# A change to a kernel

A Trainium2 kernel in Tile. Each change is traced through the code before it is run; then its result is given, and at the end why.

## The inputs

The reference program's inputs, by name, type and shape:

~~~text
x: float32 [16, 128, 512]
ctx_512: float32 [16, 128, 128]
L0_ffn_gate_weight: float32 [32, 512]
L0_ffn_e_bias: float32 [32]
L0_ffn_w1: float32 [32, 256, 512]
L0_ffn_w2: float32 [32, 512, 256]
L0_ffn_w3: float32 [32, 256, 512]
L0_ffn_shared_w1: float32 [256, 512]
L0_ffn_shared_w2: float32 [512, 256]
L0_ffn_shared_w3: float32 [256, 512]
~~~

## The kernel

This version passes the check below. Parts that the changes do not touch are left out, as marked.

~~~python
from contextlib import ExitStack, nullcontext
import concourse.bass as bass
import concourse.tile as tile
from concourse import mybir
from concourse.bass import ts
from concourse.masks import make_identity
from concourse._compat import with_exitstack
F32 = mybir.dt.float32
F16 = mybir.dt.float16
I32 = mybir.dt.int32
AF = mybir.ActivationFunctionType
ALU = mybir.AluOpType
AX = mybir.AxisListType
PSUM = bass.MemoryType.PSUM
DRAM = bass.MemoryType.DRAM
P = 128
EPS = 1e-5
HD = 16
G = 4
NG = 8
TOPK_GROUP = 4
SCALING = 2.5
LOWEST = -3.4e38
TOPK = 8
NW = 3
ROOM = [704, 660, 640, 628, 616, 608, 604, 600, 596, 584, 580, 560, 544, 540, 540, 536]
ROOM += [528, 520, 512, 512, 508, 500, 496, 492, 488, 480, 480, 472, 464, 460, 448, 440]
CAPS = (
    [704, 672] + [640] * 3 + [608] * 6 + [576] + [544] * 6 + [512] * 7 + [480] * 5 + [448] * 2
)
ORDER = [18, 0, 11, 1, 29, 2, 3, 4]
ORDER += [r for k in range(6) for r in (5 + k, 12 + k)]
ORDER += [*range(19, 29), 30, 31]
BIG = 32768
WARM = 18
FILL = {-1: 4, 0: 3}
# ... lines 37 to 52 left out
):
    nc = tc.nc
    B, S, D = x.shape
    E, _, ND, I = w1.shape
    NI = I // P
    KV = D // HD // G
    NT = B
    NTB = NT // 4
    TB = 512
    GE = E // NG
    begins = [sum(CAPS[r] for r in ORDER[:k]) for k in range(E + 1)]
    begin_of = {r: begins[k] for k, r in enumerate(ORDER)}
    NS = begins[E] // P
    const = ctx.enter_context(tc.tile_pool(name="const", bufs=1))
    xpool = ctx.enter_context(tc.tile_pool(name="xp", bufs=1))
    xnp = ctx.enter_context(tc.tile_pool(name="xnp", bufs=3))
    dram = ctx.enter_context(tc.tile_pool(name="dram", bufs=1, space=DRAM))
    ident = const.tile([P, P], F32, name="ident")
    xs = [xpool.tile([P, D], F32, tag=f"x{b}", name=f"x{b}") for b in range(B)]
    xnT = [
        xpool.tile([P, ND, TB], F32, tag=f"xnT{k}", name=f"xnT{k}") for k in range(NTB)
    ]
    def layernorm_stats(b, mv):
        st = xnp.tile([P, 6], F32, tag="st", name="st")
        nc.vector.bn_stats(st, xs[b])
        nc.vector.bn_aggr(mv[:, b, :], st)
    def layernorm_rstd(mv, rstd, eng):
        n = mv.shape[1]
        ve = xnp.tile([P, B], F32, tag="ve", name="ve")[:, 0:n]
        eng.tensor_scalar(ve, mv[:, :, 1], EPS, None, ALU.add)
        r = xnp.tile([P, B], I32, tag="r", name="r")[:, 0:n]
# ... lines 84 to 87 left out
        h = xnp.tile([P, B], F32, tag="h", name="h")[:, 0:n]
# ... lines 89 to 99 left out
    def normalized_T(b, mv, rstd, dst, ps_tr):
        xn = xnp.tile([P, D], F32, tag="xn", name="xn")
        nc.vector.tensor_scalar(
            xn, xs[b], mv[:, b, 0:1], rstd[:, b : b + 1], ALU.subtract, ALU.mult
        )
        tr = ps_tr.tile([P, ND, P], F32, tag="tr", name="tr")
        for k in range(ND):
            nc.tensor.transpose(tr[:, k, :], xn[:, ts(k, P)], ident)
        nc.scalar.copy(dst, tr)
        return xn
    rc = ctx.enter_context(tc.tile_pool(name="rc", bufs=1))
    fp = ctx.enter_context(tc.tile_pool(name="fp", bufs=2))
    sap = ctx.enter_context(tc.tile_pool(name="sap", bufs=1))
    mv1 = const.tile([P, B, 2], F32, name="mv1")
    rstd1 = const.tile([P, B], F32, name="rstd1")
    mv2 = const.tile([P, B, 2], F32, name="mv2")
    rstd2 = const.tile([P, B], F32, name="rstd2")
    logits = const.tile([P, NT, E], F32, name="logits")
    gw = const.tile([P, ND, E], F32, name="gw")
    eb = const.tile([P, E], F32, name="eb")
    sup = const.tile([P, 2, ND, I], F32, name="sup")
    sdn = const.tile([P, NI, D], F32, name="sdn")
    rows = dram.tile([NT * P, D + E], F32, name="rows")
    not_small = const.tile([1, 1], I32, name="not_small")
    token = const.tile([P, NS], I32, name="token")
    owner = const.tile([P, E], F32, name="owner")
    owner2 = const.tile([P, E - 1], F32, name="owner2")
    order = const.tile([1, E], I32, name="order")
    limit = const.tile([P, E], F32, name="limit")
    more = const.tile([1, 1], I32, name="more")
    def first_rstd(first, n, eng=nc.vector):
        bs = slice(first, first + n)
        layernorm_rstd(mv1[:, bs, :], rstd1[:, bs], eng)
    def iota(shape, pattern, mult, dtype, name, base=0):
        i = ints.tile(shape, I32, tag="i", name="i")
        nc.gpsimd.iota(i, pattern, base=base, channel_multiplier=mult)
        f = rc.tile(shape, dtype, name=name)
        nc.gpsimd.tensor_copy(f, i)
        return f
    def fixed(shape, dtype, name, value):
        t = rc.tile(shape, dtype, name=name)
        nc.gpsimd.memset(t, value)
        return t
    SYNC = mybir.DependencyInfo(mybir.DependencyClass.Sync, mybir.DependencyReason.DATA)
    ORDERED = {
# ... lines 145 to 150 left out
    in_order.enter_context(tc.manual_schedule(engines=ORDERED))
    table = const.tile([P, 1], F32, name="table")
    nc.vector.memset(table, 0.0)
    wz = const.tile([P, P], F32, name="wz")
    nc.vector.memset(wz, 0.0)
    make_identity(nc, ident)
    ints = ctx.enter_context(tc.tile_pool(name="ints", bufs=2))
# ... lines 158 to 165 left out
    before = fixed([P, P], F16, "before", 0.0)
# ... lines 167 to 173 left out
    for i in range(1, NG):
        nc.gpsimd.memset(tri[:, i, 0:i], 1.0)
    def second_rstd(first, n, eng=nc.vector):
        bs = slice(first, first + n)
        layernorm_rstd(mv2[:, bs, :], rstd2[:, bs], eng)
    xn2 = {}
    def gate_rows(b, eng):
        xn = xnp.tile([P, D], F32, tag="xn", name="xn")
        eng.tensor_scalar(
            xn, xs[b], mv2[:, b, 0:1], rstd2[:, b : b + 1], ALU.subtract, ALU.mult
        )
        nc.sync.dma_start(rows[ts(b, P), 0:D], xn)
        xn2[b] = xn
    def gate_turn(b, pool, tag="tr", copy=nc.scalar.copy):
        xn = xn2.pop(b)
        tr = pool.tile([P, ND, P], F32, tag=tag, name="tr")
        for k in range(ND):
            nc.tensor.transpose(tr[:, k, :], xn[:, ts(k, P)], ident)
        copy(xnT[b // 4][:, :, ts(b % 4, P)], tr)
    def gate_logits(b, ps_lg):
        cols = ts(b % 4, P)
        lg = ps_lg.tile([P, 2 * P], F32, tag="lg", name="lg")[:, 0:E]
        for k in range(ND):
            nc.tensor.matmul(
                lg,
                lhsT=xnT[b // 4][:, k, cols],
                rhs=gw[:, k, :],
                start=(k == 0),
                stop=(k == ND - 1),
            )
        nc.vector.tensor_copy(logits[:, b, :], lg)
    acts = [sap.tile([P, NI, TB], F32, name=f"sa{k}") for k in range(NTB)]
    def shared_up(k, i, bank, later, products):
        g, u = bank(), bank()
        sl = fp.tile([P, TB], F32, tag="ssl", name="ssl")
        for w, acc in ((0, g), (1, u)):
            for d in range(ND):
                nc.tensor.matmul(
                    acc,
                    lhsT=sup[:, w, d, ts(i, P)],
                    rhs=xnT[k][:, d, :],
                    start=(d == 0),
                    stop=(d == ND - 1),
                )
                if d == ND - 1 and w == 0:
                    later.append(lambda: nc.scalar.activation(sl, g, AF.Silu))
                if d == ND - 1 and w == 1:
                    products.append(
                        lambda: nc.vector.tensor_tensor(acts[k][:, i, :], sl, u, ALU.mult)
                    )
                yield
    HP = 2 * HD
    NJ = KV // 2
    quarter = [slice(4 * k, 4 * k + 4) for k in range(NTB)]
    def attention_small():
        with ExitStack() as ph:
            kpool = ph.enter_context(tc.tile_pool(name="kp", bufs=1))
            ap2 = ph.enter_context(tc.tile_pool(name="ap2", bufs=2))
            pp = ph.enter_context(tc.tile_pool(name="pp", bufs=5))
            ps_sc = ph.enter_context(tc.tile_pool(name="ps_sc", bufs=2, space=PSUM))
            ps_tr = ph.enter_context(tc.tile_pool(name="ps_tr", bufs=1, space=PSUM))
            ps_lg = ph.enter_context(tc.tile_pool(name="ps_lg", bufs=1, space=PSUM))
            ps_oT = ph.enter_context(tc.tile_pool(name="ps_oT", bufs=1, space=PSUM))
            ps_o = ph.enter_context(tc.tile_pool(name="ps_o", bufs=1, space=PSUM))
            qTs, ps, oTs, xqs = {}, {}, {}, {}
            cn = kpool.tile([P, B, KV * HD], F32, name="cn")
            cTs = kpool.tile([P, B, P], F32, name="cTs")
            def load_keys(k, eng):
                eng.dma_start(
                    cTs[:, quarter[k], :], cT[quarter[k]].rearrange("b e t -> e b t")
                )
            def load_values(k, eng):
                eng.dma_start(
                    cn[:, quarter[k], :], c[quarter[k]].rearrange("b t e -> t b e")
                )
# ... lines 249 to 256 left out
            for k in range(1, NTB):
# ... lines 258 to 261 left out
                if k == 1:
                    nc.sync.dma_start(gw, gwT)
                    nc.sync.dma_start(eb, e_bias.to_broadcast([P, E]))
            nc.sync.dma_start(sup[:, 0], sw1)
            nc.sync.dma_start(sup[:, 1], sw3)
            nc.sync.dma_start(sdn, sw2)
            warm = ps_o.tile([P, P], F32, tag="o", name="warm")
            def keep_warm(n):
                for _ in range(n):
                    nc.tensor.matmul(warm, lhsT=wz, rhs=wz, start=True, stop=True)
            keep_warm(WARM)
            nc.scalar.activation(table, table, AF.Exp)
            odd = kpool.tile([P, 2], F32, name="odd")
# ... lines 275 to 281 left out
            kzs = [kpool.tile([P, 4, 2, P], F32, name=f"kz{k}") for k in range(2)]
            vas = [kpool.tile([P, 4, KV, HP], F32, name=f"va{k}") for k in range(2)]
            def keys(k):
                for i in range(2):
                    to, of = kzs[k % 2][:, :, i, :], cTs[:, quarter[k], :]
                    if k == 0:
                        nc.scalar.activation(to, of, AF.Copy, scale=odd[:, i : i + 1])
                    else:
                        nc.gpsimd.tensor_scalar(to, of, odd[:, i : i + 1], None, ALU.mult)
            def fixed_values(k, eng):
                eng.memset(vas[k], 0.0)
                eng.memset(vas[k][:, :, :, HD : HD + 1], 1.0)
            def values_of(k):
                (nc.gpsimd.tensor_copy if k else nc.scalar.copy)(
                    vas[k % 2][:, :, :, 0:HD].rearrange("p b k d -> p (b k) d"),
                    cn[:, quarter[k], :].rearrange("p b (k d) -> p (b k) d", d=HD),
                )
            kn = kpool.tile([P, NTB, 4 * KV], F32, name="kn")
            def key_lengths(k):
                sq = kpool.tile([P, 4 * KV, HD], F32, tag="sq", name="sq")
                nc.scalar.activation(
                    sq.rearrange("p k d -> p (k d)"),
                    cn[:, quarter[k], :].rearrange("p b e -> p (b e)"),
                    AF.Square,
                )
                nc.vector.tensor_reduce(kn[:, k, :], sq, AX.X, ALU.add)
            km = kpool.tile([P, 1], F32, name="km")
            kTs = []
            def longest():
                nc.vector.tensor_reduce(km, kn, AX.XY, ALU.max)
            def longest_turned():
                kTs.append(ps_lg.tile([P, 2 * P], F32, tag="lg", name="kT")[0:1, 0:P])
                nc.tensor.transpose(kTs[0], km, ident)
            def compare_lengths():
                kmax = kpool.tile([1, 1], F32, name="kmax")
                nc.vector.tensor_reduce(kmax, kTs[0], AX.X, ALU.max)
                nc.vector.tensor_scalar(
                    not_small, kmax, 75.0**2 * HD / D, None, ALU.is_ge
                )
            def rows_of(b):
                xqs[b] = ap2.tile([P, G, KV, HD], F32, tag="xq", name="xq")
                nc.vector.tensor_scalar(
                    xqs[b].rearrange("p g k d -> p k g d"),
                    xs[b].rearrange("p (k g d) -> p k g d", g=G, d=HD),
                    mv1[:, b, 0:1],
                    rstd1[:, b : b + 1],
                    ALU.subtract,
                    ALU.mult,
                )
# ... lines 331 to 337 left out
            def queries(b):
                xn = xqs.pop(b)
                tr = ps_tr.tile([P, G, P], F32, tag="tr", name="tr")
                for g in range(G):
                    nc.tensor.transpose(
                        tr[:, g, :], xn[:, g].rearrange("p k d -> p (k d)"), ident
                    )
                qT = ap2.tile([P, G, P], F32, tag="qT", name="qT")
                nc.vector.tensor_copy(qT, tr)
                qTs[b] = qT
            def scores(b, i):
                scs = [
                    ps_sc.tile([P, 2, G, P], F32, tag="sc", name="sc") for _ in range(NJ // 2)
                ]
                for j in range(NJ):
                    rows = slice(j * HP, (j + 1) * HP)
                    nc.tensor.matmul(
                        scs[j // 2][:, j % 2],
                        lhsT=kzs[b // 4 % 2][rows, b % 4, i, :],
                        rhs=qTs[b][rows],
                        start=True,
                        stop=True,
                        tile_position=(j * HP, 0),
                    )
                for j, sc in enumerate(scs):
                    p = pp.tile([P, 2, G, P], F32, tag="p", name="p")
                    nc.scalar.activation(p, sc, AF.Exp, scale=1.0 / HD**0.5)
                    ps[b, i, 2 * j], ps[b, i, 2 * j + 1] = p[:, 0], p[:, 1]
            def values(b, i):
                oT = ps_oT.tile([P, G, P], F32, tag="oT", name="oT")
                for j in range(NJ):
                    nc.tensor.matmul(
                        oT[j * HP : (j + 1) * HP],
                        lhsT=vas[b // 4 % 2][:, b % 4, 2 * j + i, :],
                        rhs=ps.pop((b, i, j)),
                        start=True,
                        stop=True,
                        tile_position=(0, j * HP),
                    )
                t = ap2.tile([P, G, P], F32, tag="oTs", name="oTs")
                nc.vector.tensor_copy(t, oT)
                oTs[b, i] = t
            def added(b, i):
                t = oTs.pop((b, i))
                o = ps_o.tile([P, G, NJ, HP], F32, tag="o", name="o")
                for g in range(G):
                    nc.tensor.transpose(
                        o[:, g].rearrange("p j e -> p (j e)"), t[:, g, :], ident
                    )
                ri = ap2.tile([P, G, NJ], F32, tag="ri", name="ri")
                nc.vector.reciprocal(ri, o[:, :, :, HD])
                at = ap2.tile([P, G, NJ, HD], F32, tag="at", name="at")
                nc.vector.tensor_tensor(
                    at,
                    o[:, :, :, 0:HD],
                    ri.unsqueeze(3).to_broadcast([P, G, NJ, HD]),
                    ALU.mult,
                )
                part = xs[b].rearrange("p (j i g d) -> p i g j d", i=2, g=G, d=HD)[:, i]
                nc.gpsimd.tensor_tensor(part, part, at, ALU.add)
            parts_of = {}
            fold = kpool.tile([P, E], F32, name="fold")
            def fold_of():
                nc.vector.tensor_reduce(
                    fold, ident.rearrange("p (k e) -> p e k", e=E), AX.X, ALU.add
                )
            def gate_parts(b):
                lgT = ps_lg.tile([P, 2 * P], F32, tag="lg", name="lgT")
                for k in range(ND):
                    nc.tensor.matmul(
                        lgT[k * E : (k + 1) * E],
                        lhsT=gw[:, k, :],
                        rhs=xnT[b // 4][:, k, ts(b % 4 // 2, 2 * P)],
                        start=True,
                        stop=True,
                        tile_position=(0, k * E),
                    )
                parts_of[b] = ap2.tile([P, 2 * P], F32, tag="lgTs", name="lgTs")
                nc.scalar.copy(parts_of[b], lgT)
            def gate_sums(b):
                t = parts_of.pop(b)
                lg = ps_lg.tile([P, 2 * P], F32, tag="lg", name="lg2")[:, 0 : 2 * E]
                for i in range(2):
                    nc.tensor.matmul(
                        lg[:, ts(i, E)], lhsT=t[:, ts(i, P)], rhs=fold, start=True, stop=True
                    )
                nc.vector.tensor_copy(
                    logits[:, b : b + 2, :], lg.rearrange("p (b e) -> p b e", e=E)
                )
            items = [(b, i) for b in range(B) for i in range(2)]
            N = len(items)
            head, tail = {}, {}
            def at_head(n, f, *a):
                head.setdefault(n, []).append((f, a))
            def at_tail(n, f, *a):
                tail.setdefault(n, []).append((f, a))
# ... lines 434 to 453 left out
            for k in range(NTB):
                at_head(17 + k, key_lengths, k)
            at_head(21, longest)
            at_tail(21, longest_turned)
            at_tail(22, compare_lengths)
            turned, parts, sums = {}, {}, {}
            at_head(4, fold_of)
            step = 0
            for first, n in ((0, 4), (4, 4), (8, 2), (10, 2)):
                for b in range(first, first + n):
                    at_tail(2 * b + 4, layernorm_stats, b, mv2)
                done = 2 * (first + n - 1) + 4
                at_head(done + 1, second_rstd, first, n, nc.gpsimd)
                for b in range(first, first + n):
                    step = max(step + 1, done + 3)
                    at_head(step, gate_rows, b, nc.gpsimd)
                    turned[step + (2 if b < 10 else 1)] = b
                    if b % 2 and b < 10:
                        parts[step + 3], sums[step + 4] = b - 1, b - 1
            at_tail(28, layernorm_stats, 12, mv2)
            at_head(30, layernorm_stats, 13, mv2)
            at_head(30, second_rstd, 12, 2, nc.gpsimd)
            at_tail(31, gate_rows, 12, nc.vector)
            queries(0)
            keep_warm(FILL[-1])
            for n in range(N):
                for f, a in head.get(n, ()):
                    f(*a)
                scores(*items[n])
                if n == 1:
                    queries(1)
                if n > 0:
                    values(*items[n - 1])
                if n in parts:
                    gate_parts(parts[n])
                if n % 2 == 0 and 0 < n // 2 < B - 1:
                    queries(n // 2 + 1)
                keep_warm(FILL.get(n, 0))
                if n in sums:
                    gate_sums(sums[n])
                if n > 1:
                    added(*items[n - 2])
                if n in turned:
                    gate_turn(turned[n], ps_tr)
                for f, a in tail.get(n, ()):
                    f(*a)
            gu = ps_sc.tile([P, 2, G, P], F32, tag="sc", name="gu")
            banks = iter([gu[:, i].rearrange("p g s -> p (g s)") for i in range(2)])
            later, products = [], []
            matmuls = shared_up(0, 0, lambda: next(banks), later, products)
            def filler(n):
                for _ in range(n):
                    next(matmuls)
            added(*items[N - 2])
            values(*items[N - 1])
            gate_rows(13, nc.vector)
            gate_turn(12, ps_tr)
            added(*items[N - 1])
            gate_turn(13, ps_tr)
            layernorm_stats(14, mv2)
            gate_parts(10)
            filler(1)
            gate_sums(10)
            nc.scalar.activation(table, table, AF.Sigmoid)
            layernorm_stats(15, mv2)
# ... lines 519 to 521 left out
            filler(2)
            gate_rows(15, nc.vector)
            gate_rows(14, nc.vector)
            gate_sums(12)
            gate_turn(15, ps_tr)
            gate_turn(14, ps_o, "o", nc.vector.tensor_copy)
            filler(1)
            gate_parts(14)
            gate_sums(14)
            filler(3)
            return later, products
    def attention_general():
        for b in range(B):
            nc.sync.dma_start(xs[b], x[b])
        with ExitStack() as ph:
            ps_tr = ph.enter_context(tc.tile_pool(name="ps_tr", bufs=1, space=PSUM))
            kpool = ph.enter_context(tc.tile_pool(name="kp", bufs=1))
            ap2 = ph.enter_context(tc.tile_pool(name="ap2", bufs=2))
            ap3 = ph.enter_context(tc.tile_pool(name="ap3", bufs=3))
            ps_sc = ph.enter_context(tc.tile_pool(name="ps_sc", bufs=3, space=PSUM))
            ps_pT = ph.enter_context(tc.tile_pool(name="ps_pT", bufs=2, space=PSUM))
            ps_o = ph.enter_context(tc.tile_pool(name="ps_o", bufs=2, space=PSUM))
            NKB = 2
            kbds = []
            for i in range(NKB):
                kb = kpool.tile([P, ND, 2 * G, P], F32, tag=f"kbd{i}", name=f"kbd{i}")
                (nc.gpsimd if i else nc.vector).memset(kb, 0.0)
                kbds.append(kb)
            def load_bd(b):
                src = cT[b].rearrange("(n k d) t -> d k n t", n=ND, k=2)
                for j in range(2 * G):
                    nc.sync.dma_start(
                        kbds[b % NKB][j * HD : (j + 1) * HD, :, j, :], src[:, j // G]
                    )
# ... lines 556 to 560 left out
            def prepare(b):
                if b > 0:
                    load_bd(b)
                cv = ap3.tile([P, KV * HD], F32, tag="cv", name="cv")
                nc.sync.dma_start(cv, c[b])
                va = ap3.tile([P, KV, HD + 1], F32, tag="va", name="va")
# ... lines 567 to 570 left out
                qT = ap2.tile([P, ND, P], F32, tag="qT", name="qT")
                normalized_T(b, mv1, rstd1, qT, ps_tr)
                qTs[b], vas[b] = qT, va
            def scores(b, k):
                sc = ps_sc.tile([P, G, P], F32, tag="sc", name="sc")
                nc.tensor.matmul(
                    sc,
                    lhsT=qTs[b][:, k // 2, :],
                    rhs=kbds[b % NKB][:, k // 2, (k % 2) * G : (k % 2 + 1) * G, :],
                    start=True,
                    stop=True,
                )
                mx = ap3.tile([P, G], F32, tag="mx", name="mx")
                nc.vector.tensor_reduce(mx, sc, AX.X, ALU.max)
                ex = ap3.tile([P, G, P], F32, tag="ex", name="ex")
                nc.vector.tensor_tensor(
                    ex, sc, mx.unsqueeze(2).to_broadcast([P, G, P]), ALU.subtract
                )
                nc.scalar.activation(ex, ex, AF.Exp, scale=1.0 / HD**0.5)
                scs[b, k] = ex
            def transposed(b, k):
                ex = scs.pop((b, k))
                pp = ps_pT.tile([P, G, P], F32, tag="pp", name="pp")
                for g in range(G):
                    nc.tensor.transpose(pp[:, g, :], ex[:, g, :], ident)
                pT = ap3.tile([P, G, P], F32, tag="pT", name="pT")
                nc.scalar.copy(pT, pp)
                pTs[b, k] = pT
            HK = KV // 2
            def values(b, k):
                pT = pTs.pop((b, k))
                if k % HK == 0:
                    os[b] = ps_o.tile([P, HK, G, HD + 1], F32, tag="o", name="o")
                o = os[b]
                for g in range(G):
                    nc.tensor.matmul(
                        o[:, k % HK, g, :],
                        lhsT=pT[:, g, :],
                        rhs=vas[b][:, k, :],
                        start=True,
                        stop=True,
                    )
                if k % HK == HK - 1:
                    of = o.rearrange("p k g e -> p (k g) e")
                    ri = ap2.tile([P, HK * G], F32, tag="ri", name="ri")
                    nc.vector.reciprocal(ri, of[:, :, HD])
                    at = ap2.tile([P, HK * G, HD], F32, tag="at", name="at")
                    nc.vector.tensor_tensor(
                        at,
                        of[:, :, 0:HD],
                        ri.unsqueeze(2).to_broadcast([P, HK * G, HD]),
                        ALU.mult,
                    )
                    half = xs[b][:, ts(k // HK, HK * G * HD)]
                    nc.gpsimd.tensor_tensor(
                        half, half, at.rearrange("p h d -> p (h d)"), ALU.add
                    )
# ... lines 628 to 639 left out
        with ExitStack() as ph:
            ps_lg = ph.enter_context(tc.tile_pool(name="ps_lg", bufs=1, space=PSUM))
            ps_tr = ph.enter_context(tc.tile_pool(name="ps_tr", bufs=1, space=PSUM))
            for b in range(B):
                layernorm_stats(b, mv2)
            second_rstd(0, B)
            for b in range(B):
                gate_rows(b, nc.vector)
                gate_turn(b, ps_tr)
                gate_logits(b, ps_lg)
    def all_weights(comb):
        with tc.tile_pool(name="rt", bufs=1) as rt:
            def new(shape, name):
                return rt.tile(shape, F32, tag=name, name=name)
# ... lines 654 to 659 left out
            NQ = NT * NG
# ... lines 661 to 717 left out
    def rest():
        with ExitStack() as ctx:
            keep = ctx.enter_context(tc.tile_pool(name="keep", bufs=1))
            wp = ctx.enter_context(tc.tile_pool(name="wp", bufs=2))
            comb = keep.tile([P, NT, E], F32, name="comb")
            nc.sync.dma_start(comb, rows.rearrange("(t p) d -> p t d", p=P)[:, :, D:])
            full = [P, NT, E]
            past = keep.tile(full, F32, name="past")
# ... lines 726 to 732 left out
            with tc.tile_pool(name="ps_tr", bufs=2, space=PSUM) as ps_tr:
                for b in range(B):
                    nc.sync.dma_start(xs[b], out[b])
                    xn2[b] = xnp.tile([P, D], F32, tag="xn", name="xn")
                    nc.sync.dma_start(xn2[b], rows[ts(b, P), 0:D])
                    gate_turn(b, ps_tr)
            def expert_sum(up, dn, e=None):
                for k in range(NTB):
                    a = wp.tile([P, NI, TB], F32, tag="a", name="a")
                    for i in range(NI):
                        gu = [ps_gu.tile([P, TB], F32, tag="gu", name="gu") for _ in range(2)]
                        for w in range(2):
                            for d in range(ND):
                                nc.tensor.matmul(
                                    gu[w],
                                    lhsT=up[:, w, d, ts(i, P)],
                                    rhs=xnT[k][:, d, :],
                                    start=(d == 0),
                                    stop=(d == ND - 1),
                                )
                        sl = wp.tile([P, TB], F32, tag="sl", name="sl")
                        nc.scalar.activation(sl, gu[0], AF.Silu)
                        nc.vector.tensor_tensor(a[:, i, :], sl, gu[1], ALU.mult)
                    for b in range(4 * k, 4 * k + 4):
                        y = ps_y.tile([P, D], F32, tag="y", name="y")
                        for i in range(NI):
                            nc.tensor.matmul(
                                y,
                                lhsT=a[:, i, ts(b % 4, P)],
                                rhs=dn[:, i, :],
                                start=(i == 0),
                                stop=(i == NI - 1),
                            )
                        if e is None:
                            nc.vector.tensor_tensor(xs[b], y, xs[b], ALU.add)
                        else:
                            nc.vector.scalar_tensor_tensor(
                                xs[b], y, comb[:, b, e : e + 1], xs[b], ALU.mult, ALU.add
                            )
# ... lines 772 to 777 left out
            with tc.If(flag > 0):
                attention_general()
                all_weights(comb)
                with ExitStack() as ph:
                    ps_gu = ph.enter_context(tc.tile_pool(name="ps_gu", bufs=4, space=PSUM))
                    ps_y = ph.enter_context(tc.tile_pool(name="ps_y", bufs=2, space=PSUM))
                    expert_sum(sup, sdn)
            with ExitStack() as ph:
                ps_gu = ph.enter_context(tc.tile_pool(name="ps_gu", bufs=4, space=PSUM))
                ps_y = ph.enter_context(tc.tile_pool(name="ps_y", bufs=2, space=PSUM))
                for e in range(E):
                    up = wp.tile([P, 2, ND, I], F32, tag="up", name="up")
                    dn = wp.tile([P, NI, D], F32, tag="dn", name="dn")
# ... lines 791 to 795 left out
    def slot_tokens(b, sr, sq, tile_q, tok, oh, engine, meanwhile=()):
        n = tile_q.shape[1]
        hr = oh.tile([P, TOPK, P], F16, tag="hr", name="hr")
        hq = oh.tile([P, TOPK, n], F16, tag="hq", name="hq")
# ... lines 800 to 806 left out
        ht = oh.tile([P, TOPK, P], F16, tag="ht", name="ht")
# ... lines 808 to 822 left out
    def finish_tokens(token, tok, oh):
        empty = oh.tile(list(tok.shape), F32, tag="empty", name="empty")
        nc.vector.tensor_scalar(empty, tok, 0.5, float(2 * NT * P), ALU.is_lt, ALU.mult)
        nc.vector.scalar_tensor_tensor(token, tok, -1.0, empty, ALU.add, ALU.add)
    def experts(ups, in_order, later, products):
# ... lines 828 to 830 left out
        wp = ctx.enter_context(tc.tile_pool(name="wp", bufs=1))
        wup = [wp.tile([P, 2, ND, I], F32, name=f"wup{r}") for r in range(NW)]
        wdn = [wp.tile([P, NI, D], F32, name=f"wdn{r}") for r in range(NW)]
        NG_BUF = 8
        xgs = [wp.tile([P, D + E], F32, name=f"xg{r}") for r in range(NG_BUF)]
        for t in xgs:
            nc.gpsimd.memset(t, 0.0)
        ranked = wp.tile([E, 2, E + 1], F32, name="ranked")
        rank_at = wp.tile([E, E], F32, name="rank_at")
# ... lines 840 to 845 left out
        in_next = wp.tile([P, E - 1], F32, name="in_next")
# ... lines 847 to 850 left out
        outside = wp.tile([P, E - 1], F32, name="outside")
# ... lines 852 to 854 left out
        token2 = wp.tile([P, E - 1], I32, name="token2")
        ps_y = ctx.enter_context(tc.tile_pool(name="ps_y", bufs=1, space=PSUM))
        ps_z = ctx.enter_context(tc.tile_pool(name="ps_z", bufs=1, space=PSUM))
        ps_gu = ctx.enter_context(tc.tile_pool(name="ps_gu", bufs=2, space=PSUM, side="right"))
        ps_rt = early.enter_context(tc.tile_pool(name="ps_rt", bufs=1, space=PSUM))
        ps_sm = early.enter_context(tc.tile_pool(name="ps_sm", bufs=2, space=PSUM))
        oh = early.enter_context(tc.tile_pool(name="oh", bufs=2))
        tok = ps_rt.tile([P, NS], F32, tag="tok", name="tok")
        last = []
# ... lines 864 to 879 left out
        def bank():
            return ps_gu.tile([P, TB], F32, tag="gu", name="gu")
        def all_ups():
            for k, i in ups:
                yield from shared_up(k, i, bank, later, products)
        matmuls = all_ups()
        def up_matmuls(n):
            for _ in range(n):
                next(matmuls, None)
        def route():
            rt = early.enter_context(tc.tile_pool(name="rt", bufs=1))
            def new(shape, name, dtype=F32, home=None):
                return rt.tile(shape, dtype, tag=home or name, name=name)
# ... lines 893 to 904 left out
            NQ = NT * NG
# ... lines 906 to 975 left out
            small = ps_sm.tile([P, 512], F32, tag="small", name="count")
# ... lines 977 to 1006 left out
            rank = ps_rt.tile([P, NT, E], F32, tag="rank", name="rank")
            nc.tensor.matmul(rank, lhsT=before, rhs=sel, start=True, stop=False)
            for b in range(NT - 1):
# ... lines 1010 to 1016 left out
                if b == 3:
                    small2 = ps_sm.tile([P, 512], F32, tag="small", name="places")
# ... lines 1019 to 1082 left out
            def flags():
                over = new([1, E], "over")
                nc.vector.tensor_copy(over, count[0:1])
                nc.vector.tensor_tensor(over, over, cap[0:1], ALU.subtract)
                most = new([1, 1], "most")
                nc.vector.tensor_reduce(most, over, AX.X, ALU.max)
                nc.vector.scalar_tensor_tensor(
                    more, most, float(ROOM[0]), not_small, ALU.is_gt, ALU.max
                )
                nc.vector.tensor_tensor(owner2, owner[:, 1:], owner[:, : E - 1], ALU.subtract)
                nc.vector.tensor_tensor(owner2, owner2, in_next, ALU.mult)
                nc.vector.tensor_tensor(owner2, owner2, owner[:, : E - 1], ALU.add)
            def weights():
                nc.vector.scalar_tensor_tensor(
                    comb,
                    comb,
                    SCALING,
                    sm.unsqueeze(2).to_broadcast([P, NT, E]),
                    ALU.mult,
                    ALU.mult,
                )
                nc.sync.dma_start(rows.rearrange("(t p) d -> p t d", p=P)[:, :, D:], comb)
            return sr, sq, weights, flags
        def shared_down(b):
            y = (ps_y, ps_z)[b % 2].tile([P, D], F32, tag="y", name="y")
            for i in range(NI):
                nc.tensor.matmul(
                    y,
                    lhsT=acts[b // 4][:, i, ts(b % 4, P)],
                    rhs=sdn[:, i, :],
                    start=(i == 0),
                    stop=(i == NI - 1),
                )
            products.append(lambda: add_down(b, y))
        def add_down(b, y):
            nc.vector.tensor_tensor(xs[b], y, xs[b], ALU.add)
            nc.sync.dma_start(out[b], xs[b])
        sr, sq, weights, flags = route()
        downs = iter(range(B))
        held = []
# ... lines 1123 to 1158 left out
        ps_x = ctx.enter_context(tc.tile_pool(name="ps_x", bufs=2, space=PSUM))
        tp = ctx.enter_context(tc.tile_pool(name="tp", bufs=3))
        pieces = []
        for k in range(E):
# ... lines 1163 to 1166 left out
            else:
                pieces.append((k, first, end))
        def parts(j):
            for n, (k, first, end) in enumerate(pieces):
                a, b = max(first, j * P), min(end, (j + 1) * P)
                if a < b:
                    yield n, a - j * P, b - j * P, a - first
        xg, yws = {}, {}
        wt = wp.tile([P, NS], F32, name="wt")
        def gather(j):
            t = xgs[j % NG_BUF]
            nc.gpsimd.indirect_dma_start(
                out=t,
                out_offset=None,
                in_=rows[:, :],
                in_offset=bass.IndirectOffsetOnAxis(ap=token[:, j : j + 1], axis=0),
                bounds_check=NT * P - 1,
                oob_is_err=False,
            )
            xg[j] = t
        H = P // 2
        NX = 4
        def turn(js):
            trs = [
                ps_x.tile([P, 2, 2, ND, H], F32, tag="trx", name="trx")
# ... lines 1192 to 1208 left out
        def turned(j, tr, copy):
# ... lines 1210 to 1225 left out
            own = tp.tile([P, E], F32, tag="own", name="own")
# ... lines 1227 to 1234 left out
        def up(n, i, w, banks):
# ... lines 1236 to 1238 left out
            acc = banks[w] = pool.tile([P, TB], F32, tag=("y" if pool is ps_z else "gu"), name="gu")
# ... lines 1240 to 1247 left out
            if w == 0:
                banks[2] = tp.tile([P, TB], F32, tag="sl", name="sl")
# ... lines 1250 to 1254 left out
        def columns(a, b):
            m = next(m for m in (P, P // 2, P // 4) if a % m == b % m == 0)
            while a < b:
                yield a, a + m
                a += m
        sent = {}
        def send(j, k, a, b):
# ... lines 1262 to 1274 left out
            for of in sent.get(k - 1, []):
                tc.add_manual_dep(ins, of.name, SYNC, reason="the place before")
            sent[k].append(ins)
        waiting = []
        def down(j, ps_y=ps_y):
            y = ps_y.tile([P, D], F32, tag="y", name="y")
# ... lines 1281 to 1295 left out
            yws[j] = tp.tile([P, D], F32, tag="yw", name="yw", bufs=4)
# ... lines 1297 to 1311 left out
        def gather_next():
            nonlocal n_gathered
            while n_gathered < min(NS, n_turned + NG_BUF):
                gather(n_gathered)
                n_gathered += 1
        def turn_next(n):
            nonlocal n_turned
            js = range(n_turned, min(n_turned + n, NS))
            gather_next()
            turn(js)
            n_turned += len(js)
        def slices_of(n):
            end = pieces[n][2]
            return -(-end // P), end // P
# ... lines 1326 to 1368 left out
):
# ... lines 1370 to 1372 left out
    def rows_inner(w):
        w = np.asarray(w)
        *lead, rows, k = w.shape
        w = w.reshape(*lead, rows, k // P, P)
        n = len(lead)
        return np.ascontiguousarray(w.transpose(*range(n), n + 2, n + 1, n))
# ... lines 1379 to 1394 left out
    for name, a in ins.items():
        arrays[f"in_{name}_dram"] = a
        args.append(
            nc.dram_tensor(
# ... lines 1399 to 1401 left out
    args.append(
        nc.dram_tensor("out_0_dram", ins["x"].shape, F32, kind="ExternalOutput").ap()
# ... lines 1404 to 1409 left out
~~~

## The check

Each version is built for the chip and then run in the instruction-level simulator with its race detector on. The run must end, and the outputs must be finite and agree with the reference within bounds. A version can fail by a data race, a semaphore race, a deadlock, NaN or inf, wrong values, a read of memory that it has not written, or a refusal by the build. The simulator fills memory that was never written with NaN and refuses most reads of bytes that still belong to an earlier tile. Tile gives a tile its slot at its first write; tiles of one tag take their slots in the order in which the code first writes them, while other ready work may be reordered; a deadlock over slots is found when the kernel is built. The race detector takes semaphore waits and drains, with what follows from them, as order. Queue order serves between TensorE's matmuls and transposes, except in the row-tile case below; on another engine it does not order a compute instruction's write after an earlier compute instruction's read, whatever the distance. It also counts as data races, when nothing orders them, two engines on one PSUM bank and 32-partition quadrant, reads included; two matmuls from different row tiles of one tiling mode into one bank and quadrant; and two Pool instructions in which different Q7 cores both read or both write the same 16 partitions, the cores being counted from each operand's start partition. A wait on an engine's compute instruction covers its earlier compute instructions. Most reads of SBUF or PSUM bytes last written under another tensor's name are refused, padding included.

## Change 1, to the kernel above

~~~diff
--- before.py
+++ after.py
@@ -184,9 +184,8 @@
         )
         nc.sync.dma_start(rows[ts(b, P), 0:D], xn)
         xn2[b] = xn
-    def gate_turn(b, pool, tag="tr", copy=nc.scalar.copy):
+    def gate_turn(b, tr, copy=nc.scalar.copy):
         xn = xn2.pop(b)
-        tr = pool.tile([P, ND, P], F32, tag=tag, name="tr")
         for k in range(ND):
             nc.tensor.transpose(tr[:, k, :], xn[:, ts(k, P)], ident)
         copy(xnT[b // 4][:, :, ts(b % 4, P)], tr)
@@ -231,10 +230,9 @@
             ap2 = ph.enter_context(tc.tile_pool(name="ap2", bufs=2))
             pp = ph.enter_context(tc.tile_pool(name="pp", bufs=5))
             ps_sc = ph.enter_context(tc.tile_pool(name="ps_sc", bufs=2, space=PSUM))
-            ps_tr = ph.enter_context(tc.tile_pool(name="ps_tr", bufs=1, space=PSUM))
+            ps_x = ph.enter_context(tc.tile_pool(name="ps_x", bufs=1, space=PSUM))
             ps_lg = ph.enter_context(tc.tile_pool(name="ps_lg", bufs=1, space=PSUM))
             ps_oT = ph.enter_context(tc.tile_pool(name="ps_oT", bufs=1, space=PSUM))
-            ps_o = ph.enter_context(tc.tile_pool(name="ps_o", bufs=1, space=PSUM))
             qTs, ps, oTs, xqs = {}, {}, {}, {}
             cn = kpool.tile([P, B, KV * HD], F32, name="cn")
             cTs = kpool.tile([P, B, P], F32, name="cTs")
@@ -265,7 +263,7 @@
             nc.sync.dma_start(sup[:, 0], sw1)
             nc.sync.dma_start(sup[:, 1], sw3)
             nc.sync.dma_start(sdn, sw2)
-            warm = ps_o.tile([P, P], F32, tag="o", name="warm")
+            warm = ps_lg.tile([P, 2 * P], F32, tag="lg", name="warm")[:, 0:P]
             def keep_warm(n):
                 for _ in range(n):
                     nc.tensor.matmul(warm, lhsT=wz, rhs=wz, start=True, stop=True)
@@ -335,36 +333,55 @@
             layernorm_stats(1, mv1)
             keys(0)
             values_of(0)
+            H = P // 2
+            halves = [slice(h * H, (h + 1) * H) for h in range(2)]
+            def transposes(*sets):
+                x = ps_x.tile([P, 2, 2, 2, P], F32, tag="x", name="x")
+                for s, (of, split, _) in enumerate(sets):
+                    for k in range(4):
+                        for h, rows in enumerate(halves):
+                            if split:
+                                to = x[:, h, :, s, ts(k, P // 4)]
+                                by = ident[rows, rows].rearrange("p (a b) -> p a b", a=2)
+                            else:
+                                to = x[:, h, k // 2, s, ts(k % 2, H)]
+                                by = ident[rows, rows]
+                            nc.tensor.matmul(
+                                to,
+                                lhsT=of[rows, k, :],
+                                rhs=by,
+                                start=True,
+                                stop=True,
+                                is_transpose=True,
+                                tile_position=(h * H, 0),
+                            )
+                for s, (_, _, then) in enumerate(sets):
+                    then(x[:, :, :, s])
             def queries(b):
-                xn = xqs.pop(b)
-                tr = ps_tr.tile([P, G, P], F32, tag="tr", name="tr")
-                for g in range(G):
-                    nc.tensor.transpose(
-                        tr[:, g, :], xn[:, g].rearrange("p k d -> p (k d)"), ident
-                    )
-                qT = ap2.tile([P, G, P], F32, tag="qT", name="qT")
-                nc.vector.tensor_copy(qT, tr)
-                qTs[b] = qT
+                xn = xqs.pop(b).rearrange("p g k d -> p g (k d)")
+                def then(x):
+                    qTs[b] = ap2.tile([P, 2, 2, P], F32, tag="qT", name="qT")
+                    nc.vector.tensor_copy(qTs[b], x)
+                return xn, False, then
             def scores(b, i):
-                scs = [
-                    ps_sc.tile([P, 2, G, P], F32, tag="sc", name="sc") for _ in range(NJ // 2)
-                ]
+                scs = [ps_sc.tile([P, 2, TB], F32, tag="sc", name="sc") for _ in range(NJ // 2)]
+                qT = qTs[b].rearrange("p h r s -> p (h r s)")
                 for j in range(NJ):
                     rows = slice(j * HP, (j + 1) * HP)
                     nc.tensor.matmul(
                         scs[j // 2][:, j % 2],
                         lhsT=kzs[b // 4 % 2][rows, b % 4, i, :],
-                        rhs=qTs[b][rows],
+                        rhs=qT[rows],
                         start=True,
                         stop=True,
                         tile_position=(j * HP, 0),
                     )
                 for j, sc in enumerate(scs):
-                    p = pp.tile([P, 2, G, P], F32, tag="p", name="p")
+                    p = pp.tile([P, 2, TB], F32, tag="p", name="p")
                     nc.scalar.activation(p, sc, AF.Exp, scale=1.0 / HD**0.5)
                     ps[b, i, 2 * j], ps[b, i, 2 * j + 1] = p[:, 0], p[:, 1]
             def values(b, i):
-                oT = ps_oT.tile([P, G, P], F32, tag="oT", name="oT")
+                oT = ps_oT.tile([P, TB], F32, tag="oT", name="oT")
                 for j in range(NJ):
                     nc.tensor.matmul(
                         oT[j * HP : (j + 1) * HP],
@@ -375,26 +392,38 @@
                         tile_position=(0, j * HP),
                     )
                 t = ap2.tile([P, G, P], F32, tag="oTs", name="oTs")
-                nc.vector.tensor_copy(t, oT)
+                nc.vector.tensor_copy(
+                    t.rearrange("p g (h s) -> p h g s", h=2),
+                    oT.rearrange("p (h g s) -> p h g s", h=2, g=G),
+                )
                 oTs[b, i] = t
-            def added(b, i):
-                t = oTs.pop((b, i))
-                o = ps_o.tile([P, G, NJ, HP], F32, tag="o", name="o")
-                for g in range(G):
-                    nc.tensor.transpose(
-                        o[:, g].rearrange("p j e -> p (j e)"), t[:, g, :], ident
-                    )
-                ri = ap2.tile([P, G, NJ], F32, tag="ri", name="ri")
+            def add(b, i, o):
+                ri = ap2.tile([P, NJ, G], F32, tag="ri", name="ri")
                 nc.vector.reciprocal(ri, o[:, :, :, HD])
-                at = ap2.tile([P, G, NJ, HD], F32, tag="at", name="at")
+                at = ap2.tile([P, NJ, G, HD], F32, tag="at", name="at")
                 nc.vector.tensor_tensor(
                     at,
                     o[:, :, :, 0:HD],
-                    ri.unsqueeze(3).to_broadcast([P, G, NJ, HD]),
+                    ri.unsqueeze(3).to_broadcast([P, NJ, G, HD]),
                     ALU.mult,
                 )
-                part = xs[b].rearrange("p (j i g d) -> p i g j d", i=2, g=G, d=HD)[:, i]
+                part = xs[b].rearrange("p (j i g d) -> p i j g d", i=2, g=G, d=HD)[:, i]
                 nc.gpsimd.tensor_tensor(part, part, at, ALU.add)
+            def added(b, i):
+                return (
+                    oTs.pop((b, i)),
+                    True,
+                    lambda x: add(b, i, x.rearrange("p h r (g e) -> p (h r) g e", e=HP)),
+                )
+            def turn_of(b):
+                def then(x):
+                    nc.scalar.copy(
+                        xnT[b // 4][:, :, ts(b % 4, P)].rearrange(
+                            "p (r k) (h s) -> p h r k s", r=2, h=2
+                        ),
+                        x.rearrange("p h r (k s) -> p h r k s", k=2),
+                    )
+                return xn2.pop(b).rearrange("p (k d) -> p k d", d=P), False, then
             parts_of = {}
             fold = kpool.tile([P, E], F32, name="fold")
             def fold_of():
@@ -458,58 +487,68 @@
             at_tail(22, compare_lengths)
             turned, parts, sums = {}, {}, {}
             at_head(4, fold_of)
-            step = 0
-            for first, n in ((0, 4), (4, 4), (8, 2), (10, 2)):
-                for b in range(first, first + n):
+            for first in range(0, 12, 3):
+                for b in range(first, first + 3):
                     at_tail(2 * b + 4, layernorm_stats, b, mv2)
-                done = 2 * (first + n - 1) + 4
-                at_head(done + 1, second_rstd, first, n, nc.gpsimd)
-                for b in range(first, first + n):
-                    step = max(step + 1, done + 3)
-                    at_head(step, gate_rows, b, nc.gpsimd)
-                    turned[step + (2 if b < 10 else 1)] = b
-                    if b % 2 and b < 10:
-                        parts[step + 3], sums[step + 4] = b - 1, b - 1
+                at_head(2 * first + 9, second_rstd, first, 3, nc.gpsimd)
+            for b in range(11):
+                n = min(2 * b + 13, b + 21)
+                turned[n] = b
+                at_head(max(n - 3, b + 19 if b > 8 else 0), gate_rows, b, nc.gpsimd)
+            at_head(30, gate_rows, 11, nc.gpsimd)
+            for b in range(0, 8, 2):
+                parts[2 * b + 16], sums[2 * b + 17] = b, b
+            parts[31] = 8
             at_tail(28, layernorm_stats, 12, mv2)
             at_head(30, layernorm_stats, 13, mv2)
             at_head(30, second_rstd, 12, 2, nc.gpsimd)
             at_tail(31, gate_rows, 12, nc.vector)
-            queries(0)
+            transposes(queries(0))
             keep_warm(FILL[-1])
             for n in range(N):
                 for f, a in head.get(n, ()):
                     f(*a)
                 scores(*items[n])
                 if n == 1:
-                    queries(1)
+                    transposes(queries(1))
                 if n > 0:
                     values(*items[n - 1])
                 if n in parts:
                     gate_parts(parts[n])
+                sets = []
                 if n % 2 == 0 and 0 < n // 2 < B - 1:
-                    queries(n // 2 + 1)
+                    sets.append(queries(n // 2 + 1))
+                if n > 1:
+                    sets.append(added(*items[n - 2]))
+                if n in turned:
+                    sets.append(turn_of(turned[n]))
+                if sets:
+                    transposes(*sets)
                 keep_warm(FILL.get(n, 0))
                 if n in sums:
                     gate_sums(sums[n])
-                if n > 1:
-                    added(*items[n - 2])
-                if n in turned:
-                    gate_turn(turned[n], ps_tr)
                 for f, a in tail.get(n, ()):
                     f(*a)
-            gu = ps_sc.tile([P, 2, G, P], F32, tag="sc", name="gu")
-            banks = iter([gu[:, i].rearrange("p g s -> p (g s)") for i in range(2)])
+            gu = ps_sc.tile([P, 2, TB], F32, tag="sc", name="gu")
+            banks = iter([gu[:, i] for i in range(2)])
             later, products = [], []
             matmuls = shared_up(0, 0, lambda: next(banks), later, products)
             def filler(n):
                 for _ in range(n):
                     next(matmuls)
-            added(*items[N - 2])
+            transposes(added(*items[N - 2]), turn_of(11))
             values(*items[N - 1])
+            gate_sums(8)
             gate_rows(13, nc.vector)
-            gate_turn(12, ps_tr)
-            added(*items[N - 1])
-            gate_turn(13, ps_tr)
+            tr, o = (
+                ps_x.tile([P, 2, ND, P], F32, tag="x", name="tr")[:, k] for k in range(2)
+            )
+            gate_turn(12, tr)
+            last = oTs.pop(items[N - 1])
+            for g in range(G):
+                nc.tensor.transpose(o[:, g], last[:, g, :], ident)
+            add(*items[N - 1], o.rearrange("p g (j e) -> p j g e", e=HP))
+            gate_turn(13, tr)
             layernorm_stats(14, mv2)
             gate_parts(10)
             filler(1)
@@ -523,8 +562,8 @@
             gate_rows(15, nc.vector)
             gate_rows(14, nc.vector)
             gate_sums(12)
-            gate_turn(15, ps_tr)
-            gate_turn(14, ps_o, "o", nc.vector.tensor_copy)
+            gate_turn(15, tr)
+            gate_turn(14, o, nc.vector.tensor_copy)
             filler(1)
             gate_parts(14)
             gate_sums(14)
@@ -645,7 +684,7 @@
             second_rstd(0, B)
             for b in range(B):
                 gate_rows(b, nc.vector)
-                gate_turn(b, ps_tr)
+                gate_turn(b, ps_tr.tile([P, ND, P], F32, tag="tr", name="tr"))
                 gate_logits(b, ps_lg)
     def all_weights(comb):
         with tc.tile_pool(name="rt", bufs=1) as rt:
@@ -735,7 +774,7 @@
                     nc.sync.dma_start(xs[b], out[b])
                     xn2[b] = xnp.tile([P, D], F32, tag="xn", name="xn")
                     nc.sync.dma_start(xn2[b], rows[ts(b, P), 0:D])
-                    gate_turn(b, ps_tr)
+                    gate_turn(b, ps_tr.tile([P, ND, P], F32, tag="tr", name="tr"))
             def expert_sum(up, dn, e=None):
                 for k in range(NTB):
                     a = wp.tile([P, NI, TB], F32, tag="a", name="a")
~~~

### Trace

**Step 1. The diff, in order.**
- `gate_turn` takes a ready PSUM view `tr` and allocates nothing.
- Pools `ps_tr` and `ps_o` go from `attention_small`; `ps_x` (bufs=1, tag `x`) arrives.
- `warm` moves to `ps_lg`, tag `lg`.
- `transposes` is new: it allocates `x` `[P,2,2,2,P]`, issues 64-row transposes at tile positions (0,0) and (64,0), then runs each set's reader.
- `queries`, `added` and the new `turn_of` return (source, split, reader). `qT`, `p` and `oT` get column order (h g s).
- `add` uses `[P,NJ,G,...]` order.
- The head/tail schedule of stats, rstd, gate rows, turns, parts and sums is rewritten.
- The drain after the loop uses `tr, o` made from `ps_x`, for `gate_turn(12)`, the last addition, and `gate_turn` of 13, 15 and 14.
- Two other callers of `gate_turn` pass a tile of their own pool.

**Step 2. PSUM space.** An `sc` tile is 2·512·4 = 4096 B, two banks, times two bufs: four banks. An `x` tile is 2·2·2·128·4 = 4096 B, two banks with bufs=1. `lg` and `oT` take one each. The total is 4+2+1+1 = 8, all of PSUM, as 4+1+1+1+1 = 8 was.

**Step 3. Do two row tiles share a bank in `transposes`?** In `x` the stride of `h` is 2·2·128 = 512 fp32, one bank. `x[:, h, ...]` sends rows 0–63 to the first bank and rows 64–127 to the second, for every k and s. Row tiles stay in disjoint banks, which is what the Trainium skill asks of different row tiles.

**Step 4. Can `sets` hold three entries, when `s` has two places?** `turned` is min(2b+13, b+21): 13, 15, 17, 19, 21, 23, 25, 27, 29, 30, 31 for b = 0..10. Queries join at even n with n//2 < 15, hence up to 28. At n=28 there are queries and added; at 29, 30 and 31 added and a turn. Two is the maximum.

**Step 5. Layouts.** For queries, k is g, and `x[:, h, k//2, s, ts(k%2, 64)]` gives columns (h g s). `scores` flattens in that order, and so do `p` and `oT`. The copy `"p g (h s) -> p h g s"` against `"p (h g s) -> p h g s"` restores t[:, g, token]. In the split form rows are (j e): h carries j = 2h+r, and each g has 32 columns. `"p h r (g e) -> p (h r) g e"` merges because 512 = 2·256. `part` in order j g d matches `at`. For `turn_of`, r = k//2, the inner k is k%2, and h s is the token; each side folds to at most three free dims. Values agree.

**Step 6. ACT and DVE on one `x` tile.** At n=13 the set `added` is read by VectorE and `turn_of(0)` by ScalarE, in the same two banks. Both belong to one tile `x`, and Tile serializes same-bank accesses of two engines within a tensor, so this pair is ordered.

**Step 7. The new schedule.** Stats of b come at tail 2b+4, after addition (b,1) at n=2b+3. Rstd for 0–2 is at head 9 (last stats 8), for 3–5 at 15, 6–8 at 21, 9–11 at 27. Gate rows come at 10, 12, ..., 26, 28, 29, 30. Parts at 16 need turns 13 and 15; parts at 28 need 25 and 27; `parts[31] = 8` needs 29 and 30. The `xn` slots (three): at n=29 rows 8, 9 and 10 live; row 11 at 30 takes 8's slot, turned at 29; row 12 at tail 31 takes 9's, turned at 30; row 13 takes 10's, turned at 31. These hold.

**Step 8. `warm` on tag `lg`.** `FILL` has only −1 and 0, so its last matmul is at n=0; the next `lg` is at 16. `kT` lives from tail 21 to tail 22, between sums at 21 and parts at 24. No overlap appears.

**Step 9. The drain: how many tiles is `tr, o`?** The line is `ps_x.tile([P, 2, ND, P], F32, tag="x", name="tr")[:, k] for k in range(2)` inside parentheses. That is a generator expression, and its element expression includes the `tile` call. Unpacking evaluates it twice: k=0 makes tile T0 and takes its first bank; k=1 makes a second tile T1 and takes its second bank. So `tr` and `o` are not two halves of one tile. Both have tag `x`, and the pool has one slot.

**Step 10. Uses of T0 and T1 in order.** `gate_turn(12, tr)` writes T0 first, so T0 takes the only slot once the earlier `x` is free. Then `nc.tensor.transpose(o[:, g], last[:, g, :], ident)` is T1's first write, and needs the slot. T0's release depends on all its accessors, and these include `gate_turn(13, tr)` and `gate_turn(15, tr)`, both later. T1 therefore waits for `gate_turn(15, tr)`.

**Step 11. Could reordering move `gate_turn(15, tr)` ahead?** It reads the xn of `gate_rows(15, nc.vector)`, which normalizes `xs[15]`. `add(*items[N - 1], o...)` is item (15,1): it updates `xs[15]` from `o`. So row 15 needs T1's data, T1 needs T0's slot, and T0's slot is held until row 15 has been turned. The cycle is one of data, and no order of ready work breaks it. The hidden ordering lists cannot matter.

**Step 12. The other callers.** `ps_tr.tile([P, ND, P], F32, tag="tr", name="tr")` makes one tile per call, as the old body did; closed.

**Step 13. Weighing.** Layout, banks and the loop's schedule hold on the printed lines. The single fault found is the generator in the drain: two tiles on the one-slot tag `x` with interleaved, mutually dependent lives. It is certain on every schedule and is met while the slots are assigned, before any simulation. The forecast is a deadlock over slots, found at the build.

Verdict before the run: it deadlocks (chance of passing: 4 in 100).

### Result

The version deadlocked.

~~~text
DeadlockException: Deadlock detected!
Tile tr_1935 (needed by I-1941, InstMatmult from kernel.py::549) is waiting for a slot of tag 'x' of pool 'ps_x' (bufs=1); all of that tag's slots are held by tr_1934.
If the tiles on a line above must be live at the same time, raise bufs= for their tag or give some of them another tag.
  line 1444, in kernel: with tile.TileContext(nc) as tc:
~~~

## Trying a fix

Steps 9 to 11 found this fault: the generator evaluates its tile call twice. The message's `tr_1934` is T0, holding the one slot of tag `x` in `ps_x`; `tr_1935` is T1, needed by I-1941, the transposes of `last`. One tile must supply both banks.

~~~diff
--- before.py
+++ after.py
@@ -541,7 +541,6 @@
             gate_sums(8)
             gate_rows(13, nc.vector)
-            tr, o = (
-                ps_x.tile([P, 2, ND, P], F32, tag="x", name="tr")[:, k] for k in range(2)
-            )
+            pair = ps_x.tile([P, 2, ND, P], F32, tag="x", name="pair")
+            tr, o = pair[:, 0], pair[:, 1]
             gate_turn(12, tr)
             last = oTs.pop(items[N - 1])
~~~

One tile now takes the slot once the last loop-style `x` is read, and `tr` and `o` are its two banks, 512 fp32 each. Rows 12, 13 and 15 pass through the first bank; the last addition and row 14 use the second. PSUM stays at eight banks. Reuse within a bank is ordered by the tile's own dependencies. The remaining risk is a race or value fault in the new transposes or schedule, which the build failure kept from being simulated. Chance of passing: 87 in 100.

The patched version passed the check.

The run confirms that one tile behind `tr` and `o` removes the deadlock and that the new layouts and schedule, which the stopped build had left unsimulated, pass the check; the patched version was not run on a chip. The patch cures the fault. It undoes no part of the change: both views keep a bank of their own. The other printed callers of `gate_turn` make one tile per call and need no mending.

## Why change 1 failed

The rule that decides the case is the one-slot rule: with `bufs=1`, the second tile of a tag can be written only after every use of the first, and here a use of the first depends on data from the second. The check's slot rule and the build's message give it. Before the change, `gate_turn(12, ps_tr)` and `added` drew from the separate pools `ps_tr` and `ps_o`, with a fresh tile per call.

On a chip. The build stops while the instructions are being ordered, so no program exists and nothing reaches a chip.

The trace in hindsight. Steps 9 to 11 decided the case and hold. Recounting confirms 4+2+1+1 = 8 banks, turns at 13 to 31 with at most two sets, and the `gate_rows` of rows 0 to 11 at 10 to 30, with row 12 at the tail of 31. The layouts and schedule of steps 5 and 7 were not run in the failing version, since the build stopped; the patched version, which changes only how the two views are made, passed with them.

To carry over. When several views replace tiles of separate pools, count how often the `tile` call is evaluated, in a generator expression too, and check against `bufs` whether the resulting tiles' lives interleave.
